# A change to a kernel

A Trainium2 kernel in raw Bass. Each change is traced through the code before it is run; then its result is given, and at the end why.

## The inputs

From the reference program:

~~~python
kernel_name = 'mk_gnn_preln_d1_gnn_r8_34202f'
_drawn_inputs = setup_inputs
def setup_inputs(seed: int=0):
    np.random.seed(seed)
    _w = jnp.asarray
    def _rec_inputs():
        import jax
        import jax.numpy as jnp
        _gk = jax.random.key(seed)
        x = -0.000202 + 1 * jax.random.normal(jax.random.fold_in(_gk, 1), (6250, 128), jnp.float32)
        _s = jax.random.randint(jax.random.fold_in(_gk, 2), (100000,), 0, 6250, jnp.int32)
        _d = jax.random.randint(jax.random.fold_in(_gk, 3), (100000,), 0, 6250, jnp.int32)
        _loop = jnp.arange(6250, dtype=jnp.int32)
        src = jnp.concatenate([_s, _d, _loop])
        dst = jnp.concatenate([_d, _s, _loop])
        _o = jnp.argsort(dst, stable=True)
        src = src[_o]
        dst = dst[_o]
        edge_attr_32 = 0.000103221 + 1.00003 * jax.random.normal(jax.random.fold_in(_gk, 12), (206250, 32), jnp.float32)
        edge_weight = jax.random.uniform(jax.random.fold_in(_gk, 13), (206250,), jnp.float32, 0.0, 1)
        return (x, src, dst, edge_attr_32, edge_weight)
    x, src, dst, edge_attr_32, edge_weight = _rec_inputs()
    def _L0_gnn_setup():
        import jax, jax.numpy as jnp
        import numpy as np
        N_NODES = 6250
        N_EDGES = 200000
        IN_CH = 128
        EDGE_DIM = 32
        OUT_CH = 128
        key = jax.random.key(seed)
        ks = jax.random.split(key, 6)
        x = jax.random.normal(ks[0], (N_NODES, IN_CH), dtype=jnp.float32)
        row = jax.random.randint(ks[1], (N_EDGES,), 0, N_NODES, dtype=jnp.int32)
        col = jax.random.randint(ks[2], (N_EDGES,), 0, N_NODES, dtype=jnp.int32)
        norm = jax.random.uniform(ks[3], (N_EDGES,), dtype=jnp.float32)
        edge_attr = jax.random.normal(ks[4], (N_EDGES, EDGE_DIM), dtype=jnp.float32)
        fan = IN_CH + EDGE_DIM + OUT_CH
        std = jnp.sqrt(6.0 / fan)
        W = jax.random.uniform(ks[5], (IN_CH + EDGE_DIM, OUT_CH), dtype=jnp.float32, minval=-std, maxval=std)
        b = jnp.zeros((OUT_CH,), dtype=jnp.float32)
        return {'x': x, 'row': row, 'col': col, 'norm': norm, 'edge_attr': edge_attr, 'W': W, 'b': b}
    _L0_gnn_all = _L0_gnn_setup()
    _L0_gnn_in = {k: v for k, v in _L0_gnn_all.items() if k in ('W', 'b')}
    del _L0_gnn_all
    return {'x': x, 'src': src, 'dst': dst, 'edge_attr_32': edge_attr_32, 'edge_weight': edge_weight, 'L0_gnn_W': _L0_gnn_in['W'], 'L0_gnn_b': _L0_gnn_in['b']}
def setup_inputs(seed=0):
    import zlib
    import numpy as np
    out = dict(_drawn_inputs(seed))
    spreads = {'L0_gnn_b': (0.0, 0.541)}
    factors = {}
    for name, (base, spread) in spreads.items():
        noise = np.random.default_rng([zlib.crc32(name.encode()), seed]).standard_normal(out[name].shape)
        drawn = base * np.exp(spread * noise) if base else spread * noise
        out[name] = jnp.asarray(drawn.astype(out[name].dtype))
    for name, factor in factors.items():
        out[name] = (out[name] * factor).astype(out[name].dtype)
    return out
~~~

## The kernel

This version passes the check below. Lines that stand in the diff are not repeated here, as marked.

~~~python
from contextlib import ExitStack
import concourse.bass as bass
from concourse import mybir
ALU = mybir.AluOpType
ACT = mybir.ActivationFunctionType
AX = mybir.AxisListType
F32 = mybir.dt.float32
BF16 = mybir.dt.bfloat16
I32 = mybir.dt.int32
P = 128
TRIPLE = 3
CHUNKS = 12
TRIPLES = CHUNKS // TRIPLE
GROUP = CHUNKS * P
SLOTS = 3
TURN = SLOTS * TRIPLES
TABLES = 4
ROWS_RING = 6
LAG = 2
START = 8
NEVER = 8192
def gnn_kernel(nc, x, src, dst, edge_attr, edge_weight, W, b, out):
    N, F = x.shape
    E, D = edge_attr.shape
    WIN = P - D - 1
# ... lines 26 to 34 stand in the diff
    QUAD = 4
    QUADS = -(-NT // QUAD)
    WINDOWS = -(-N // WIN)
# ... lines 38 to 48 stand in the diff
        def sb(name, shape, dt):
            return ctx.enter_context(nc.sbuf_tensor(name, shape, dt))
        def bank(name):
# ... lines 52 to 57 stand in the diff
        slot_nof = sb("slot_nof", [P, WIN], F32)
        power_i = sb("power_i", [P, 1], I32)
        power = power_i[:].bitcast(F32)
        limit = sb("limit", [P, 1], F32)
        part_no = sb("part_no", [P, 1], I32)
        one_row = sb("one_row", [P, 1], F32)
        ramp_i = sb("ramp_i", [1, WINDOWS], I32)
        live = sb("live", [P, 1], F32)
        x_sb = sb("x_sb", [P, NT, F], F32)
        xb_sb = sb("xb_sb", [P, NT, F], F32)
        b_sb = sb("b_sb", [P, F], F32)
# ... lines 69 to 74 stand in the diff
        h_sb = sb("h_sb", [P, NT, F], F32)
# ... lines 76 to 85 stand in the diff
        ends = sb("ends", [DP, 2, 3], I32)
        ends_row = sb("ends_row", [1, 2, NG, 2], I32)
        ends_bc = sb("ends_bc", [P, NG, 2], I32)
        row_min = sb("row_min", [1, NG], I32)
# ... lines 90 to 98 stand in the diff
        dst_sb = sb("dst_sb", [P, SLOTS, CHUNKS], I32)
        w_sb = sb("w_sb", [P, SLOTS, CHUNKS], F32)
        hl_sb = sb("hl_sb", [2, SLOTS, GROUP], BF16)
        G_sb = sb("G_sb", [P, SLOTS, C1], F32)
        q_sb = sb("q_sb", [P, SLOTS, CHUNKS], F32)
        X_sb = sb("X_sb", [P, SLOTS, CHUNKS, P], F32)
        S_sb = sb("S_sb", [P, 2, TRIPLE, P], F32)
        M_sb = sb("M_sb", [P, 2, TRIPLE, P], F32)
        rows_sb = sb("rows_sb", [P, ROWS_RING, TRIPLE, C1], F32)
        later = sb("later", [P, ROWS_RING, TRIPLE], F32)
        index = sb("index", [P, ROWS_RING, TRIPLE], I32)
# ... lines 110 to 117 stand in the diff
        const_set = sem("const_set")
        g_slots_set = sem("g_slots_set")
        x_tail_set = sem("x_tail_set")
        ends_set = sem("ends_set")
        ends_out = sem("ends_out")
        ends_in = sem("ends_in")
        chain = sem("chain")
        passes_set = sem("passes_set")
        high_i_set = sem("high_i_set")
        high_set = sem("high_set")
        low_set = sem("low_set")
# ... lines 129 to 136 stand in the diff
        hT_set = sem("hT_set")
        g_ready = sem("g_ready")
# ... lines 139 to 145 stand in the diff
        same_set = sem("same_set")
        M_ready = sem("M_ready")
        M_set = sem("M_set")
        Y_ready = sem("Y_ready")
        rows_set = sem("rows_set")
        later_set = sem("later_set")
        index_set = sem("index_set")
        sent = sem("sent")
# ... lines 154 to 288 stand in the diff
                act.wait_ge(M_ready, done(t))
                act.wait_ge(Y_ready, done(t - 2))
                act.copy(M_sb[:, u % 2].rearrange("p k c -> p (k c)"), M_ps[u % 2][:, 0:TRIPLE * P]).then_inc(M_set, 1)
            def copy_rows(t, u):
# ... lines 293 to 356 stand in the diff
            def small(ins):
# ... lines 358 to 406 stand in the diff
            small(dve.tensor_tensor(row_max[:], ends_row[:, 1, :, 0], ends_row[:, 1, :, 1], ALU.max))
# ... lines 408 to 425 stand in the diff
                dve.wait_ge(q_set, whole + 1)
            def make_X_S(t, u):
                s, v = u // TRIPLES, u % TRIPLES
                for k in range(TRIPLE * v, TRIPLE * v + TRIPLE):
                    dve.tensor_scalar(X_sb[:, s, k, 0:WIN], slot_nof[:], q_sb[:, s, k:k + 1], w_sb[:, s, k:k + 1], ALU.is_equal, ALU.mult)
                dve.wait_ge(same_row, done(t))
                dve.wait_ge(M_ready, done(t - 2))
                dve.tensor_tensor(S_sb[:, u % 2], bc_ps[u % 2][:, 0:TRIPLE * P].rearrange("p (k c) -> p k c", c=P),
                                  src_sb[:, s, TRIPLE * v:TRIPLE * v + TRIPLE].unsqueeze(2).to_broadcast([P, TRIPLE, P]),
                                  ALU.is_equal).then_inc(same_set, 1)
            def make_index(t, u):
                s, v = u // TRIPLES, u % TRIPLES
                o = u % ROWS_RING
                dve.wait_ge(rows_set, done(t))
# ... lines 440 to 486 stand in the diff
                pe.wait_ge(h_set, q + 1)
                if q >= 2:
                    pe.wait_ge(hT_set, q - 1)
                for t in range(n):
                    last = pe.transpose(bc_ps[q % 2][:, t * P:(t + 1) * P], h_sb[:, q * QUAD + t, :], ident[:])
                last.then_inc(hT_ready, 1)
                if q >= 1:
                    project(q - 1)
            project(QUADS - 1)
            pe.sem_inc(same_row, START)
# ... lines 497 to 506 stand in the diff
            def sum_same(t, u):
                s, v = u // TRIPLES, u % TRIPLES
                pe.wait_ge(same_set, done(t))
                pe.wait_ge(M_set, done(t - 2))
# ... lines 511 to 536 stand in the diff
    import numpy as _np
    import concourse.bacc as _bacc
    from concourse import mybir as _mybir
    from concourse.bass_utils import run_bass_kernel_spmd as _run
    nc = _bacc.Bacc("TRN2", target_bir_lowering=False, num_devices=1)
    arrays, args = {}, []
    for name in _INS:
        a = _np.ascontiguousarray(inputs[name])
        arrays[f"in_{name}_dram"] = a
        args.append(nc.dram_tensor(f"in_{name}_dram", a.shape, _mybir.dt.from_np(a.dtype), kind="ExternalInput").ap())
    for i, (shape, dtype) in enumerate(_OUTS):
        dt = _mybir.dt.from_np(_np.dtype(dtype))
        args.append(nc.dram_tensor(f"out_{i}_dram", shape, dt, kind="ExternalOutput").ap())
    gnn_kernel(nc, *args)
    r = _run(nc, [arrays], core_ids=[0])
    return r.results[0]["out_0_dram"]
~~~

## The check

Each version is built for the chip and then run in the instruction-level simulator with its race detector on. The run must end, and the outputs must be finite and agree with the reference within bounds. A version can fail by a data race, a semaphore race, a deadlock, NaN or inf, wrong values, a read of memory that it has not written, or a refusal by the build. The simulator fills memory that was never written with NaN and refuses most reads of bytes that still belong to an earlier tile.

## Change 1, to the kernel above

~~~diff
--- before.py
+++ after.py
@@ -26,9 +26,10 @@
     ONE = WIN
     NG = -(-E // (GROUP * SLOTS)) * SLOTS
     TURNS = NG // SLOTS
-    PAD = NG * GROUP - E
-    TAIL = E - GROUP
     FULL = (NG - 1) * GROUP
+    SHORT = -(-(E - FULL) // P)
+    SPAN = SHORT * P
+    PAD = FULL + SPAN - E
     NT = -(-N // P)
     NF = N // P
     NR = N - NF * P
@@ -38,11 +39,12 @@
     G_ROWS = (NT + 1) * P
     G_ALL = -(-(N + WINDOWS * WIN) // P) * P
     C1 = F + 1
-    assert F == P and D == 32 and 0 <= PAD < GROUP and CHUNKS * SLOTS % TABLES == 0 and TURN % ROWS_RING == 0
+    assert F == P and D == 32 and 0 < SHORT <= CHUNKS and SPAN <= E and TURNS > 2
+    assert CHUNKS * SLOTS % TABLES == 0 and TURN % ROWS_RING == 0
     tables = [nc.dram_tensor(f"table{r}", (N, F), F32).ap() for r in range(TABLES)]
     g_dram = nc.dram_tensor("g_rows", (G_ALL, F), F32).ap()
-    w_dram = nc.dram_tensor("weights_padded", (NG * GROUP,), F32).ap()
-    hl_dram = nc.dram_tensor("src_high_low", (2, NG * GROUP), BF16).ap()
+    w_last = nc.dram_tensor("weights_of_last_group", (SPAN,), F32).ap()
+    hl_dram = nc.dram_tensor("src_high_low", (2, FULL + SPAN), BF16).ap()
     ends_dram = nc.dram_tensor("group_ends", (2, 2 * NG), I32).ap()
     ctx = ExitStack()
     with ctx:
@@ -52,6 +54,9 @@
             return ctx.enter_context(nc.psum_tensor(name, [P, 512], F32))
         def sem(name):
             return ctx.enter_context(nc.semaphore(name))
+        cuts = [0, 4, 16, 32, NF]
+        STEP = 6
+        parts = [(t, min(t + STEP, NF), P) for t in range(0, NF, STEP)] + [(NF, NF + 1, NR)]
         ident = sb("ident", [P, P], F32)
         ones2 = sb("ones2", [2, P], BF16)
         slot_no = sb("slot_no", [P, WIN], I32)
@@ -69,6 +74,7 @@
         wx_sb = sb("wx_sb", [F, F], F32)
         stats = sb("stats", [P, NT, 6], F32)
         mv = sb("mv", [P, NT, 2], F32)
+        minus_mean = sb("minus_mean", [P, NT], F32)
         var_eps = sb("var_eps", [P, NT], F32)
         sigma = sb("sigma", [P, NT], F32)
         rstd = sb("rstd", [P, NT], F32)
@@ -76,10 +82,11 @@
         hT_sb = sb("hT_sb", [P, 2, QUAD, P], F32)
         g_sb = sb("g_sb", [P, NT + 1, F], F32)
         zeros = sb("zeros", [P, N // 2], F32)
-        src_all = sb("src_all", [P, NG * CHUNKS], I32)
-        high_i = sb("high_i", [P, NG * CHUNKS], I32)
-        high = sb("high", [P, NG * CHUNKS], BF16)
-        low = sb("low", [P, NG * CHUNKS], BF16)
+        SRC_ROW = (FULL + SPAN) // P
+        src_all = sb("src_all", [P, SRC_ROW], I32)
+        high_i = sb("high_i", [P, SRC_ROW], I32)
+        high = sb("high", [P, SRC_ROW], BF16)
+        low = sb("low", [P, SRC_ROW], BF16)
         HALF = GROUP // 2
         DP = 2 * NG // 3
         dst_all = sb("dst_all", [DP, 3, HALF], I32)
@@ -90,9 +97,9 @@
         row_max = sb("row_max", [1, NG], I32)
         row_span = sb("row_span", [1, NG], I32)
         widest = sb("widest", [1, 1], F32)
-        more = sb("more", [1, WINDOWS], F32)
-        more_n = sb("more_n", [1, 1], F32)
-        passes_i = sb("passes_i", [1, 1], I32)
+        wider = sb("wider", [1, WINDOWS], F32)
+        wider_n = sb("wider_n", [1, 1], F32)
+        more_i = sb("more_i", [1, 1], I32)
         win_base = sb("win_base", [P, NG], F32)
         ea_sb = sb("ea_sb", [P, SLOTS, CHUNKS, D], F32)
         src_sb = sb("src_sb", [P, SLOTS, CHUNKS], I32)
@@ -110,8 +117,12 @@
         bc_ps = [bank(f"bc_ps{i}") for i in range(2)]
         M_ps = [bank(f"M_ps{i}") for i in range(2)]
         Y_ps = [bank(f"Y_ps{i}") for i in range(2)]
+        g_ps = M_ps + Y_ps
+        G_BANKS = len(g_ps)
         x_in = [sem(f"x_in{i}") for i in range(4)]
-        w_in = sem("w_in")
+        wx_in = sem("wx_in")
+        we_in = sem("we_in")
+        b_in = sem("b_in")
         dst_in = sem("dst_in")
         src_in = sem("src_in")
         zeros_set = sem("zeros_set")
@@ -129,8 +140,10 @@
         hl_out = sem("hl_out")
         w_out = sem("w_out")
         x_bias_set = sem("x_bias_set")
+        slots_set = sem("slots_set")
         table_set = [sem(f"table_set{r}") for r in range(TABLES)]
-        stat_set = sem("stat_set")
+        mean_set = sem("mean_set")
+        var_set = sem("var_set")
         h_set = sem("h_set")
         sigma_set = sem("sigma_set")
         hT_ready = sem("hT_ready")
@@ -139,7 +152,8 @@
         g_set = sem("g_set")
         g_out = sem("g_out")
         past_out = sem("past_out")
-        group_in = [sem(f"group_in{s}") for s in range(SLOTS)]
+        edges_in = [sem(f"edges_in{s}") for s in range(SLOTS)]
+        window_in = [sem(f"window_in{s}") for s in range(SLOTS)]
         slot_taken = sem("slot_taken")
         q_set = sem("q_set")
         same_row = sem("same_row")
@@ -154,135 +168,189 @@
         table_done = [sem(f"table_done{r}") for r in range(TABLES)]
         live_cleared = sem("live_cleared")
         windows_moved = sem("windows_moved")
-        added = sem("added")
-        sum_in = [sem(f"sum_in{i}") for i in range(2)]
+        pass_begun = sem("pass_begun")
+        tables_over = sem("tables_over")
+        last_in = sem("last_in")
+        sum_in = [sem(f"sum_in{i}") for i in range(len(parts))]
         sum_set = sem("sum_set")
         sum_chain = sem("sum_chain")
-        sum_out = [sem(f"sum_out{i}") for i in range(2)]
+        sum_out = sem("sum_out")
+        CONSTS = 6
+        ALL_CONSTS = CONSTS + 2
+        def part_of(t):
+            return max(i for i in range(4) if cuts[i] <= t)
         def done(t):
             return t + 1 + START
-        def all_turns(eng, turn, before_more=None):
+        def adds(r, kind, c=SLOTS * CHUNKS):
+            ring = TABLES if kind == "middle" else TABLES - 1
+            if kind == "last":
+                c = min(c, (SLOTS - 1) * CHUNKS + SHORT)
+            return len(range(r, c, ring)) if r < ring else 0
+        def added(r, p, i, kind, c):
+            a_pass = (TURNS - 1) * adds(r, "middle") + adds(r, "last")
+            if kind == "first":
+                return adds(r, kind, c)
+            return p * a_pass + i * adds(r, "middle") + (adds(r, "first") - adds(r, "middle") + adds(r, kind, c))
+        def all_turns(eng, turn, after_first=None, before_more=None, next_pass=None):
             eng.wait_ge(passes_set, 1)
-            passes = eng.value_load(passes_i[0:1, 0:1], min_val=1, max_val=WINDOWS)
-            turn(0, 0, 0, True)
-            with eng.Fori(1, TURNS) as i:
-                turn(0, i, i, False)
-            with eng.If(passes > 1):
+            more = eng.value_load(more_i[0:1, 0:1], min_val=0, max_val=WINDOWS - 1)
+            turn(0, 0, 0, "first")
+            if after_first:
+                after_first()
+            with eng.Fori(1, TURNS - 1) as i:
+                turn(0, i, i, "middle")
+            with eng.If(more > 0):
                 if before_more:
                     before_more()
-                with eng.Fori(1, passes) as p:
-                    with eng.Fori(0, TURNS) as i:
-                        turn(p, p * TURNS + i, i, False)
-            return passes
+                with eng.Fori(0, more) as p:
+                    turn(p, p * TURNS + (TURNS - 1), TURNS - 1, "last")
+                    if next_pass:
+                        next_pass(p + 1)
+                    with eng.Fori(0, TURNS - 1) as i:
+                        turn(p + 1, p * TURNS + i + TURNS, i, "middle")
+            turn(more, more * TURNS + (TURNS - 1), TURNS - 1, "last")
+            return more
         block = ctx.enter_context(nc.Block())
-        cuts = [0, 12, 24, 36, NF]
-        STEP = 7
-        steps = [(t, min(t + STEP, NF)) for t in range(0, NF, STEP)]
         def rows_of(a, t0, t1):
             return a[t0 * P:t1 * P, :].rearrange("(t p) f -> p t f", p=P)
-        acc_in = [[x_sb[:, 0:STEP], x_sb[:, STEP:2 * STEP], x_sb[:, 2 * STEP:3 * STEP], x_sb[:, 3 * STEP:4 * STEP]],
-                  [h_sb[:, 0:STEP], h_sb[:, STEP:2 * STEP], h_sb[:, 2 * STEP:3 * STEP], h_sb[:, 3 * STEP:4 * STEP]]]
-        parts = [(t0, t1, P) for t0, t1 in steps] + [(NF, NF + 1, NR)]
-        def final_loads(sp):
-            for i, (t0, t1, np_) in enumerate(parts):
-                if i >= 2:
-                    sp.wait_ge(sum_out[i % 2], 16 * (i // 2))
-                for r in range(TABLES):
-                    to = acc_in[i % 2][r][0:np_, 0:t1 - t0, :]
-                    of = rows_of(tables[r], t0, t1) if np_ == P else tables[r][NF * P:N, :]
-                    sp.dma_start(to if np_ == P else to[:, 0, :], of).then_inc(sum_in[i % 2], 16)
+        acc_in = [h_sb, xb_sb, g_sb, x_sb]
+        LAST = TABLES - 1
+        def load_part(sp, r, part, loaded):
+            t0, t1, np_ = part
+            to = acc_in[r][0:np_, t0:t1, :]
+            if np_ == P:
+                sp.dma_start(to, rows_of(tables[r], t0, t1)).then_inc(loaded, 16)
+            else:
+                sp.dma_start(to[:, 0, :], tables[r][NF * P:N, :]).then_inc(loaded, 16)
+        def clear_table(eng, r, half):
+            flat = tables[r].rearrange("n f -> (n f)").rearrange("(p h c) -> h p c", p=P, h=2)
+            eng.dma_start(flat[half], zeros[:]).then_inc(table_set[r], 16)
         @block.sync
         def _(sp):
-            x_tiles = x[0:NF * P, :].rearrange("(t p) f -> p t f", p=P)
             for i in range(4):
-                sp.dma_start(x_sb[:, cuts[i]:cuts[i + 1], :], x_tiles[:, cuts[i]:cuts[i + 1], :]).then_inc(x_in[i], 16)
+                sp.dma_start(x_sb[:, cuts[i]:cuts[i + 1], :], rows_of(x, cuts[i], cuts[i + 1])).then_inc(x_in[i], 16)
+                if i == 0:
+                    sp.dma_start(wx_sb[:], W[0:F, :]).then_inc(wx_in, 16)
             sp.wait_ge(x_tail_set, 1)
             sp.dma_start(x_sb[0:NR, NF, :], x[NF * P:N, :]).then_inc(x_in[3], 16)
-            sp.dma_start(wx_sb[:], W[0:F, :]).then_inc(w_in, 16)
+            sp.wait_ge(g_slots_set, 1)
+            for s in range(SLOTS):
+                sp.dma_start(G_sb[WIN + 1:P, s, 0:F], W[F:F + D, :]).then_inc(we_in, 16)
+            sp.wait_ge(zeros_set, 1)
+            clear_table(sp, 1, 0)
             sp.wait_ge(ends_set, 1)
             for a in range(2):
                 sp.dma_start(ends_dram[a, :].rearrange("(p s) -> p s", s=3), ends[:, a, :]).then_inc(ends_out, 16)
             sp.wait_ge(ends_out, 32)
             sp.dma_start(ends_row[:].rearrange("o a g h -> o (a g h)"), ends_dram.rearrange("a g -> (a g)")[None, :]).then_inc(ends_in, 16)
             sp.dma_start(ends_bc[:].rearrange("p g h -> p (g h)"), ends_dram[0, :].partition_broadcast(P)).then_inc(ends_in, 16)
+            clear_table(sp, 1, 1)
+            def store_g(i):
+                t0, t1 = cuts[i], cuts[i + 1] if i < 3 else NT + 1
+                sp.wait_ge(g_set, min(-(-t1 // QUAD), QUADS))
+                sp.dma_start(rows_of(g_dram, t0, t1), g_sb[:, t0:t1, :]).then_inc(g_out, 16)
+            store_g(0)
+            store_g(1)
             sp.wait_ge(high_set, 1)
             sp.wait_ge(low_set, 1)
             for r, part in enumerate((high, low)):
                 sp.dma_start(hl_dram[r, :].rearrange("(p c) -> p c", p=P), part[:]).then_inc(hl_out, 16)
-            sp.wait_ge(g_slots_set, 1)
-            for s in range(SLOTS):
-                sp.dma_start(G_sb[WIN + 1:P, s, 0:F], W[F:F + D, :]).then_inc(w_in, 16)
-            for i in range(4):
-                t0, t1 = cuts[i], cuts[i + 1] if i < 3 else NT + 1
-                sp.wait_ge(g_set, min(-(-t1 // QUAD), QUADS))
-                sp.dma_start(g_dram[t0 * P:t1 * P, :].rearrange("(t p) f -> p t f", p=P), g_sb[:, t0:t1, :]).then_inc(g_out, 16)
-            sp.wait_ge(w_out, 48)
-            sp.wait_ge(hl_out, 32)
-            sp.wait_ge(g_out, 64)
-            def turn(p, n, i, first):
+            clear_table(sp, 2, 0)
+            sp.wait_ge(x_bias_set, 1)
+            sp.dma_start(rows_of(tables[0], 0, NF), xb_sb[:, 0:NF, :]).then_inc(table_set[0], 16)
+            sp.dma_start(tables[0][NF * P:N, :], xb_sb[0:NR, NF, :]).then_inc(table_set[0], 16)
+            store_g(2)
+            store_g(3)
+            def load_edges(s, group, short):
+                k = SHORT if short else CHUNKS
+                e0 = E - SPAN if short else group * GROUP
+                sp.dma_start(hl_sb[:, s, :].rearrange("r (p k) -> r p k", k=CHUNKS)[:, :, 0:k] if short else hl_sb[:, s, :],
+                             hl_dram[:, FULL:FULL + SPAN].rearrange("r (p k) -> r p k", k=k) if short
+                             else hl_dram[:, bass.ds(e0, GROUP)]).then_inc(edges_in[s], 16)
+                for to, of in ((src_sb, src), (dst_sb, dst), (w_sb, edge_weight)):
+                    some = w_last[:] if short and of is edge_weight else of[bass.ds(e0, k * P)]
+                    sp.dma_start(to[:, s, 0:k], some.rearrange("(p k) -> p k", p=P)).then_inc(edges_in[s], 16)
+                sp.dma_start(ea_sb[:, s, 0:k, :], edge_attr[bass.ds(e0, k * P), :].rearrange("(p k) d -> p k d", p=P)).then_inc(edges_in[s], 16)
+            def load_window(s, group, p):
+                base = sp.value_load(row_min[0:1, bass.ds(group, 1)], min_val=0, max_val=N - 1)
+                sp.dma_start(G_sb[0:WIN, s, 0:F], g_dram[bass.ds(base + p * WIN, WIN), :]).then_inc(window_in[s], 16)
+            def turn(p, n, i, kind):
+                if kind == "first":
+                    sp.wait_ge(hl_out, 32)
+                    sp.wait_ge(w_out, 32)
+                    for s in range(SLOTS):
+                        load_edges(s, s, False)
+                    sp.wait_ge(g_out, 64)
+                    for s in range(SLOTS):
+                        load_window(s, s, 0)
+                    return
                 for s in range(SLOTS):
                     group = i * SLOTS + s
-                    whole = n * SLOTS + s
-                    if s == SLOTS - 1 and not first:
-                        over = (i // (TURNS - 1)) * PAD
-                        e0 = nc.s_assert_within(group * GROUP - over, 0, TAIL)
-                    else:
-                        e0 = group * GROUP
-                    sp.wait_ge(index_set, done(whole * TRIPLES - SLOTS * TRIPLES + TRIPLES - 1))
+                    sp.wait_ge(index_set, done(n * TURN - TURN + s * TRIPLES + TRIPLES - 1))
                     sp.sem_inc(slot_taken, 1)
-                    sp.dma_start(hl_sb[:, s, :], hl_dram[:, bass.ds(group * GROUP, GROUP)]).then_inc(group_in[s], 16)
-                    for to, of in ((src_sb, src), (dst_sb, dst), (w_sb, w_dram)):
-                        at = e0 if of is not w_dram else group * GROUP
-                        sp.dma_start(to[:, s, :], of[bass.ds(at, GROUP)].rearrange("(p k) -> p k", p=P)).then_inc(group_in[s], 16)
-                    sp.dma_start(ea_sb[:, s, :, :], edge_attr[bass.ds(e0, GROUP), :].rearrange("(p k) d -> p k d", p=P)).then_inc(group_in[s], 16)
-                    base = sp.value_load(row_min[0:1, bass.ds(group, 1)], min_val=0, max_val=N - 1)
-                    sp.dma_start(G_sb[0:WIN, s, 0:F], g_dram[bass.ds(base + p * WIN, WIN), :]).then_inc(group_in[s], 16)
+                    load_edges(s, group, kind == "last" and s == SLOTS - 1)
+                    load_window(s, group, p)
+            def after_first():
+                for half in range(2):
+                    clear_table(sp, LAST, half)
             def clear_past_end():
                 most = zeros.shape[1] // F
                 cut = [*range(G_ROWS, G_ALL, most * P), G_ALL]
                 for a0, a1 in zip(cut, cut[1:]):
                     sp.dma_start(g_dram[a0:a1, :].rearrange("(p c) f -> p (c f)", p=P), zeros[:, 0:(a1 - a0) // P * F]).then_inc(past_out, 16)
                 sp.wait_ge(past_out, 16 * (len(cut) - 1))
-            all_turns(sp, turn, clear_past_end)
-            sp.wait_ge(added, 1)
-            final_loads(sp)
+            more = all_turns(sp, turn, after_first, clear_past_end)
+            for r in (LAST, *range(LAST)):
+                sp.wait_ge(table_done[r], added(r, more, TURNS - 1, "last", SLOTS * CHUNKS) * 16)
+                sp.sem_inc(tables_over, 1)
+                if r == LAST:
+                    for part in ((0, NF, P), parts[-1]):
+                        load_part(sp, r, part, last_in)
+            for part, loaded in zip(parts, sum_in):
+                for r in range(LAST):
+                    load_part(sp, r, part, loaded)
         @block.scalar
         def _(act):
             flat = dst_all[:].rearrange("p s c -> p (s c)")
             row = 3 * HALF
             most = 80
+            act.dma_start(b_sb[:], b.partition_broadcast(P)).then_inc(b_in, 16)
             act.dma_start(flat[0:most, :], dst[0:most * row].rearrange("(p c) -> p c", c=row)).then_inc(dst_in, 16)
             act.dma_start(flat[most:DP - 1, :], dst[most * row:(DP - 1) * row].rearrange("(p c) -> p c", c=row)).then_inc(dst_in, 16)
             act.dma_start(flat[DP - 1:DP, 0:HALF], dst[None, (DP - 1) * row:FULL]).then_inc(dst_in, 16)
-            act.dma_start(flat[DP - 1:DP, HALF:row], dst[None, TAIL:E]).then_inc(dst_in, 16)
-            row = NG * CHUNKS
+            act.dma_start(flat[DP - 1:DP, HALF:row], dst[None, E - GROUP:E]).then_inc(dst_in, 16)
+            row = SRC_ROW
             most = 112
             act.dma_start(src_all[0:most, :], src[0:most * row].rearrange("(p c) -> p c", c=row)).then_inc(src_in, 16)
             act.dma_start(src_all[most:P - 1, :], src[most * row:(P - 1) * row].rearrange("(p c) -> p c", c=row)).then_inc(src_in, 16)
-            act.dma_start(src_all[P - 1:P, 0:row - GROUP], src[None, (P - 1) * row:FULL]).then_inc(src_in, 16)
-            act.dma_start(src_all[P - 1:P, row - GROUP:row], src[None, TAIL:E]).then_inc(src_in, 16)
-            act.dma_start(b_sb[:], b.partition_broadcast(P)).then_inc(w_in, 16)
-            act.dma_start(w_dram[0:FULL].rearrange("(p c) -> p c", p=P), edge_weight[0:FULL].rearrange("(p c) -> p c", p=P)).then_inc(w_out, 16)
-            act.dma_start(w_dram[None, FULL + PAD:NG * GROUP], edge_weight[None, FULL:E]).then_inc(w_out, 16)
+            act.dma_start(src_all[P - 1:P, 0:row - SPAN], src[None, (P - 1) * row:FULL]).then_inc(src_in, 16)
+            act.dma_start(src_all[P - 1:P, row - SPAN:row], src[None, E - SPAN:E]).then_inc(src_in, 16)
+            act.dma_start(w_last[None, PAD:SPAN], edge_weight[None, FULL:E]).then_inc(w_out, 16)
             act.wait_ge(zeros_set, 1)
-            act.dma_start(w_dram[None, FULL:FULL + PAD], zeros[0:1, 0:PAD]).then_inc(w_out, 16)
-            for r in range(1, TABLES):
-                for half in range(2):
-                    act.dma_start(tables[r].rearrange("n f -> (n f)").rearrange("(p h c) -> h p c", p=P, h=2)[half], zeros[:]).then_inc(table_set[r], 16)
-            act.wait_ge(src_in, 64)
-            act.wait_ge(high_i_set, 1)
-            act.copy(high[:], high_i[:]).then_inc(high_set, 1)
-            for q in range(QUADS):
+            act.dma_start(w_last[None, 0:PAD], zeros[0:1, 0:PAD]).then_inc(w_out, 16)
+            def make_h(q):
+                t0, t1 = q * QUAD, min(q * QUAD + QUAD, NT)
+                act.wait_ge(mean_set, part_of(t0) + 1)
+                for t in range(t0, t1):
+                    last = act.activation(h_sb[:, t, :], x_sb[:, t, :], ACT.Relu, bias=minus_mean[:, t:t + 1])
+                last.then_inc(h_set, 1)
+            def copy_hT(q):
                 n = min(QUAD, NT - q * QUAD)
-                act.wait_ge(h_set, q + 1)
-                act.sqrt(sigma[:, q * QUAD:q * QUAD + n], var_eps[:, q * QUAD:q * QUAD + n]).then_inc(sigma_set, 1)
                 act.wait_ge(hT_ready, q + 1)
                 if q >= 2:
                     act.wait_ge(g_ready, q - 1)
                 act.copy(hT_sb[:, q % 2, 0:n, :], bc_ps[q % 2][:, 0:n * P].rearrange("p (t c) -> p t c", c=P)).then_inc(hT_set, 1)
-            act.wait_ge(x_bias_set, 1)
-            act.dma_start(rows_of(tables[0], 0, NF), xb_sb[:, 0:NF, :]).then_inc(table_set[0], 16)
-            act.dma_start(tables[0][NF * P:N, :], xb_sb[0:NR, NF, :]).then_inc(table_set[0], 16)
+            for q in range(QUADS):
+                if q == G_BANKS:
+                    act.wait_ge(var_set, 1)
+                    act.sqrt(sigma[:], var_eps[:]).then_inc(sigma_set, 1)
+                if q == QUADS // 2:
+                    act.wait_ge(high_i_set, 1)
+                    act.copy(high[:], high_i[:]).then_inc(high_set, 1)
+                make_h(q)
+                if q >= 1:
+                    copy_hT(q - 1)
+            copy_hT(QUADS - 1)
             act.sem_inc(M_set, START)
             act.sem_inc(rows_set, START)
             def copy_M(t, u):
@@ -293,64 +361,72 @@
                 act.wait_ge(Y_ready, done(t))
                 act.wait_ge(sent, done(t - ROWS_RING + 2))
                 act.copy(rows_sb[:, u % ROWS_RING].rearrange("p k c -> p (k c)"), Y_ps[u % 2][:, 0:TRIPLE * C1]).then_inc(rows_set, 1)
-            def turn(p, n, i, first):
+            def turn(p, n, i, kind):
                 for u in range(TURN):
                     t = n * TURN + u
                     copy_M(t, u)
-                    if not (first and u == 0):
+                    if not (kind == "first" and u == 0):
                         copy_rows(t - 1, (u - 1) % TURN)
-            passes = all_turns(act, turn)
-            copy_rows(passes * (TURNS * TURN) - 1, TURN - 1)
+            more = all_turns(act, turn)
+            copy_rows(more * (TURNS * TURN) + (TURNS * TURN - 1), TURN - 1)
             for i, (t0, t1, np_) in enumerate(parts):
                 act.wait_ge(sum_set, i + 1)
-                of = acc_in[i % 2][0][0:np_, 0:t1 - t0, :]
-                to = rows_of(out, t0, t1) if np_ == P else out[NF * P:N, :]
-                act.dma_start(to, of if np_ == P else of[:, 0, :]).then_inc(sum_out[i % 2], 16)
-            for i in range(2):
-                act.wait_ge(sum_out[i], 16 * ((len(parts) + 1 - i) // 2))
+                of = acc_in[LAST][0:np_, t0:t1, :]
+                if np_ == P:
+                    act.dma_start(rows_of(out, t0, t1), of).then_inc(sum_out, 16)
+                else:
+                    act.dma_start(out[NF * P:N, :], of[:, 0, :]).then_inc(sum_out, 16)
+            act.wait_ge(sum_out, 16 * len(parts))
         @block.gpsimd
         def _(pool):
             pool.memset(x_sb[:, NF, :], 0.0).then_inc(x_tail_set, 1)
             pool.memset(ident[:], 0.0).then_inc(const_set, 1)
-            pool.wait_ge(const_set, 1)
-            pool.affine_select(out=ident[:], in_=ident[:], compare_op=ALU.not_equal, fill=1.0, base=0, pattern=[[-1, P]], channel_multiplier=1).then_inc(const_set, 1)
-            pool.memset(ones2[:], 1.0).then_inc(const_set, 1)
             pool.iota(slot_no[:], [[1, WIN]], base=0, channel_multiplier=0).then_inc(const_set, 1)
             pool.iota(power_i[:], [[1, 1]], base=(127 + 63) << 23, channel_multiplier=-(1 << 23)).then_inc(const_set, 1)
             pool.iota(part_no[:], [[1, 1]], base=0, channel_multiplier=1).then_inc(const_set, 1)
             pool.iota(ramp_i[:], [[WIN, WINDOWS]], base=WIN, channel_multiplier=0).then_inc(const_set, 1)
             pool.memset(live[:], 1.0).then_inc(const_set, 1)
             pool.memset(G_sb[:], 0.0).then_inc(g_slots_set, 1)
+            pool.wait_ge(const_set, CONSTS)
+            pool.affine_select(out=ident[:], in_=ident[:], compare_op=ALU.not_equal, fill=1.0, base=0, pattern=[[-1, P]], channel_multiplier=1).then_inc(const_set, 1)
+            pool.memset(ones2[:], 1.0).then_inc(const_set, 1)
+            pool.memset(zeros[:], 0.0).then_inc(zeros_set, 1)
             pool.memset(g_sb[:, NT, :], 0.0).then_inc(g_slots_set, 1)
-            pool.wait_ge(w_in, 80)
+            pool.wait_ge(b_in, 16)
             for i in range(4):
                 pool.wait_ge(x_in[i], 16 + 16 * (i == 3))
                 t0, t1 = cuts[i], cuts[i + 1] + (i == 3)
                 last = pool.tensor_tensor(xb_sb[:, t0:t1, :], x_sb[:, t0:t1, :], b_sb[:].unsqueeze(1).to_broadcast([P, t1 - t0, F]), ALU.add)
             last.then_inc(x_bias_set, 1)
             pool.sem_inc(sent, START)
-            for r in range(TABLES):
-                pool.wait_ge(table_set[r], 32)
             bound = pool.alloc_register("last_row")
-            def turn(p, n, i, first):
+            def turn(p, n, i, kind):
                 for u in range(TURN):
                     t = n * TURN + u
+                    if kind == "last" and u * TRIPLE >= (SLOTS - 1) * CHUNKS + SHORT:
+                        pool.wait_ge(index_set, done(t))
+                        pool.sem_inc(sent, 1)
+                        continue
                     for k in range(TRIPLE):
                         c = u * TRIPLE + k
-                        r = c % TABLES
-                        before = n * (TURN * TRIPLE // TABLES) + c // TABLES
-                        pool.wait_ge(table_done[r], before * 16)
+                        if kind == "last" and c >= (SLOTS - 1) * CHUNKS + SHORT:
+                            break
+                        r = c % (TABLES if kind == "middle" else LAST)
+                        if kind == "first" and c < LAST:
+                            pool.wait_ge(table_set[r], 32)
+                        else:
+                            pool.wait_ge(table_done[r], added(r, p, i, kind, c) * 16)
                         if k == 0:
                             pool.wait_ge(index_set, done(t))
+                        over = k == TRIPLE - 1 or (kind == "last" and c == (SLOTS - 1) * CHUNKS + SHORT - 1)
                         pool.reg_alu(bound, pool.zero_reg, N - 1, ALU.add)
                         pool.indirect_dma_start(
                             tables[r], bass.IndirectOffsetOnAxis(index[:, u % ROWS_RING, k:k + 1], 0),
                             rows_sb[:, u % ROWS_RING, k, 0:F], None, bounds_check=bound, oob_is_err=False,
-                            compute_op=ALU.add, engine_sem=sent if k == TRIPLE - 1 else None).then_inc(table_done[r], 16)
-            passes = all_turns(pool, turn)
-            for r in range(TABLES):
-                pool.wait_ge(table_done[r], passes * (TURNS * TURN * TRIPLE // TABLES * 16))
-            pool.sem_inc(added, 1)
+                            compute_op=ALU.add, engine_sem=sent if over else None).then_inc(table_done[r], 16)
+            def after_first():
+                pool.wait_ge(table_set[LAST], 32)
+            all_turns(pool, turn, after_first)
         @block.vector
         def _(dve):
             steps_done = [0]
@@ -358,49 +434,45 @@
                 steps_done[0] += 1
                 ins.then_inc(chain, 1)
                 dve.wait_ge(chain, steps_done[0])
-            dve.memset(zeros[:], 0.0).then_inc(zeros_set, 1)
-            dve.wait_ge(dst_in, 64)
-            dve.tensor_reduce(ends[:, 0, :], dst_all[:], AX.X, ALU.min)
-            dve.tensor_reduce(ends[:, 1, :], dst_all[:], AX.X, ALU.max).then_inc(ends_set, 1)
-            dve.wait_ge(src_in, 64)
-            dve.tensor_scalar(high_i[:], src_all[:], -P, None, ALU.bitwise_and).then_inc(high_i_set, 1)
-            dve.wait_ge(high_i_set, 1)
-            dve.tensor_tensor(low[:], src_all[:], high_i[:], ALU.subtract).then_inc(low_set, 1)
-            dve.wait_ge(const_set, 8)
+            dve.wait_ge(const_set, CONSTS)
             dve.tensor_copy(slot_nof[:], slot_no[:])
             dve.tensor_scalar(limit[:], power, 2.5, None, ALU.mult)
             small(dve.tensor_scalar(one_row[:], part_no[:], float(ONE), None, ALU.is_equal))
-            dve.wait_ge(g_slots_set, 2)
-            for s in range(SLOTS):
-                for k in range(CHUNKS):
-                    dve.tensor_copy(X_sb[:, s, k, ONE:ONE + 1], power)
-                last = dve.tensor_copy(G_sb[:, s, F:C1], one_row[:])
-            small(last)
+            dve.wait_ge(g_slots_set, 1)
+            dve.tensor_copy(X_sb[:, :, :, ONE].rearrange("p s k -> p (s k)"), power.to_broadcast([P, SLOTS * CHUNKS]))
+            dve.tensor_copy(G_sb[:, :, F], one_row[:].to_broadcast([P, SLOTS])).then_inc(slots_set, 1)
+            for i in range(4):
+                dve.wait_ge(x_in[i], 16 + 16 * (i == 3))
+                tiles = range(cuts[i], cuts[i + 1] + (i == 3))
+                for t in tiles:
+                    last = dve.bn_stats(stats[:, t, :], x_sb[:, t, :])
+                small(last)
+                for t in tiles:
+                    last = dve.bn_aggr(mv[:, t, :], stats[:, t, :])
+                small(last)
+                dve.tensor_scalar(minus_mean[:, tiles[0]:tiles[-1] + 1], mv[:, tiles[0]:tiles[-1] + 1, 0], -1.0, None, ALU.mult).then_inc(mean_set, 1)
+            dve.tensor_scalar(var_eps[:], mv[:, :, 1], 1e-5, None, ALU.add).then_inc(var_set, 1)
+            def least_and_greatest():
+                dve.wait_ge(dst_in, 64)
+                dve.tensor_reduce(ends[:, 0, :], dst_all[:], AX.X, ALU.min)
+                dve.tensor_reduce(ends[:, 1, :], dst_all[:], AX.X, ALU.max).then_inc(ends_set, 1)
+            def high_and_low():
+                dve.wait_ge(src_in, 64)
+                dve.tensor_scalar(high_i[:], src_all[:], -P, None, ALU.bitwise_and).then_inc(high_i_set, 1)
+                dve.wait_ge(high_i_set, 1)
+                dve.tensor_tensor(low[:], src_all[:], high_i[:], ALU.subtract).then_inc(low_set, 1)
             def scale_g(q):
                 n = min(QUAD, NT - q * QUAD)
                 t0 = q * QUAD
-                dve.wait_ge(sigma_set, q + 1)
-                small(dve.reciprocal(rstd[:, t0:t0 + n], sigma[:, t0:t0 + n]))
                 dve.wait_ge(g_ready, q + 1)
-                dve.tensor_tensor(g_sb[:, t0:t0 + n, :], M_ps[q % 2][:, 0:n * P].rearrange("p (t c) -> p t c", c=P),
+                dve.tensor_tensor(g_sb[:, t0:t0 + n, :], g_ps[q % G_BANKS][:, 0:n * P].rearrange("p (t c) -> p t c", c=P),
                                   rstd[:, t0:t0 + n].unsqueeze(2).to_broadcast([P, n, F]), ALU.mult).then_inc(g_set, 1)
+            high_and_low()
+            dve.wait_ge(sigma_set, 1)
+            small(dve.reciprocal(rstd[:], sigma[:]))
             for q in range(QUADS):
-                t0, t1 = q * QUAD, min(q * QUAD + QUAD, NT)
-                i = [j for j in range(4) if cuts[j] <= t0 < cuts[j + 1] + (j == 3)][0]
-                dve.wait_ge(x_in[i], 16 + 16 * (i == 3))
-                for t in range(t0, t1):
-                    last = dve.bn_stats(stats[:, t, :], x_sb[:, t, :])
-                small(last)
-                for t in range(t0, t1):
-                    last = dve.bn_aggr(mv[:, t, :], stats[:, t, :])
-                small(last)
-                dve.tensor_scalar(var_eps[:, t0:t1], mv[:, t0:t1, 1], 1e-5, None, ALU.add)
-                for t in range(t0, t1):
-                    last = dve.tensor_scalar(h_sb[:, t, :], x_sb[:, t, :], mv[:, t, 0:1], 0.0, ALU.subtract, ALU.max)
-                last.then_inc(h_set, 1)
-                if q >= 2:
-                    scale_g(q - 2)
-            for q in range(QUADS - 2, QUADS):
+                if q == G_BANKS:
+                    least_and_greatest()
                 scale_g(q)
             dve.wait_ge(ends_in, 32)
             dve.tensor_tensor(row_min[:], ends_row[:, 0, :, 0], ends_row[:, 0, :, 1], ALU.min)
@@ -408,18 +480,16 @@
             dve.tensor_tensor(win_base[:], ends_bc[:, :, 0], ends_bc[:, :, 1], ALU.min)
             small(dve.tensor_tensor(row_span[:], row_max[:], row_min[:], ALU.subtract))
             small(dve.tensor_reduce(widest[:], row_span[:], AX.X, ALU.max))
-            small(dve.tensor_scalar(more[:], ramp_i[:], widest[:, 0:1], None, ALU.is_le))
-            small(dve.tensor_reduce(more_n[:], more[:], AX.X, ALU.add))
-            dve.tensor_scalar(passes_i[:], more_n[:], 1.0, None, ALU.add).then_inc(passes_set, 1)
+            small(dve.tensor_scalar(wider[:], ramp_i[:], widest[:, 0:1], None, ALU.is_le))
+            small(dve.tensor_reduce(wider_n[:], wider[:], AX.X, ALU.add))
+            dve.tensor_copy(more_i[:], wider_n[:]).then_inc(passes_set, 1)
             dve.sem_inc(same_set, START)
             dve.sem_inc(index_set, START)
             dve.sem_inc(later_set, START)
             def prepare(p, i, n, s):
                 group = i * SLOTS + s
                 whole = n * SLOTS + s
-                if s == 0:
-                    dve.wait_ge(windows_moved, p)
-                dve.wait_ge(group_in[s], (n + 1) * (6 * 16))
+                dve.wait_ge(edges_in[s], (n + 1) * (5 * 16))
                 dve.tensor_scalar(q_sb[:, s, :], dst_sb[:, s, :], win_base[:, bass.ds(group, 1)], None, ALU.subtract).then_inc(q_set, 1)
                 dve.scalar_tensor_tensor(X_sb[:, s, :, WIN + 1:P], ea_sb[:, s, :, :], live[:, 0:1],
                                          w_sb[:, s, :].unsqueeze(2).to_broadcast([P, CHUNKS, D]), ALU.mult, ALU.mult)
@@ -440,47 +510,42 @@
                 dve.tensor_scalar(later[:, o, :], rows_sb[:, o, :, F], limit[:, 0:1], float(NEVER), ALU.is_gt, ALU.mult).then_inc(later_set, 1)
                 dve.wait_ge(later_set, done(t))
                 dve.tensor_tensor(index[:, o, :], later[:, o, :], src_sb[:, s, TRIPLE * v:TRIPLE * v + TRIPLE], ALU.add).then_inc(index_set, 1)
-            def turn(p, n, i, first):
+            def turn(p, n, i, kind):
                 for u in range(TURN):
                     t = n * TURN + u
                     if u % TRIPLES == 0:
                         prepare(p, i, n, u // TRIPLES)
                     make_X_S(t, u)
-                    if not (first and u < LAG):
+                    if not (kind == "first" and u < LAG):
                         make_index(t - LAG, (u - LAG) % TURN)
-            dve.wait_ge(passes_set, 1)
-            passes = dve.value_load(passes_i[0:1, 0:1], min_val=1, max_val=WINDOWS)
-            turn(0, 0, 0, True)
-            with dve.Fori(1, TURNS) as i:
-                turn(0, i, i, False)
-            with dve.If(passes > 1):
-                with dve.Fori(1, passes) as p:
-                    dve.memset(live[:], 0.0).then_inc(live_cleared, 1)
-                    dve.wait_ge(live_cleared, p)
-                    dve.tensor_scalar(win_base[:], win_base[:], float(WIN), None, ALU.add).then_inc(windows_moved, 1)
-                    with dve.Fori(0, TURNS) as i:
-                        turn(p, p * TURNS + i, i, False)
+            def next_pass(p):
+                dve.memset(live[:], 0.0).then_inc(live_cleared, 1)
+                dve.wait_ge(live_cleared, p)
+                dve.tensor_scalar(win_base[:], win_base[:], float(WIN), None, ALU.add).then_inc(windows_moved, 1)
+                dve.wait_ge(windows_moved, p)
+                dve.sem_inc(pass_begun, 1)
+            more = all_turns(dve, turn, next_pass=next_pass)
             for u in range(TURN - LAG, TURN):
-                make_index(passes * (TURNS * TURN) - TURN + u, u)
+                make_index(more * (TURNS * TURN) + (TURNS * TURN - TURN + u), u)
+            dve.wait_ge(last_in, 32)
             for i, (t0, t1, np_) in enumerate(parts):
-                n = t1 - t0
-                dve.wait_ge(sum_in[i % 2], 16 * TABLES * (i // 2 + 1))
-                acc = [a[0:np_, 0:n, :] for a in acc_in[i % 2]]
-                for r in range(1, TABLES - 1):
-                    dve.tensor_tensor(acc[0], acc[0], acc[r], ALU.add).then_inc(sum_chain, 1)
-                    dve.wait_ge(sum_chain, i * (TABLES - 2) + r)
-                dve.tensor_tensor(acc[0], acc[0], acc[TABLES - 1], ALU.add).then_inc(sum_set, 1)
+                dve.wait_ge(sum_in[i], 16 * LAST)
+                acc = [a[0:np_, t0:t1, :] for a in acc_in]
+                for r in range(LAST - 1):
+                    dve.tensor_tensor(acc[LAST], acc[LAST], acc[r], ALU.add).then_inc(sum_chain, 1)
+                    dve.wait_ge(sum_chain, i * (LAST - 1) + r + 1)
+                dve.tensor_tensor(acc[LAST], acc[LAST], acc[LAST - 1], ALU.add).then_inc(sum_set, 1)
         @block.tensor
         def _(pe):
-            pe.wait_ge(const_set, 8)
-            pe.wait_ge(w_in, 80)
+            pe.wait_ge(const_set, ALL_CONSTS)
+            pe.wait_ge(wx_in, 16)
             def project(q):
                 n = min(QUAD, NT - q * QUAD)
                 pe.wait_ge(hT_set, q + 1)
-                if q >= 2:
-                    pe.wait_ge(g_set, q - 1)
+                if q >= G_BANKS:
+                    pe.wait_ge(g_set, q - G_BANKS + 1)
                 for t in range(n):
-                    last = pe.matmul(M_ps[q % 2][:, t * P:(t + 1) * P], hT_sb[:, q % 2, t, :], wx_sb[:], start=True, stop=True)
+                    last = pe.matmul(g_ps[q % G_BANKS][:, t * P:(t + 1) * P], hT_sb[:, q % 2, t, :], wx_sb[:], start=True, stop=True)
                 last.then_inc(g_ready, 1)
             for q in range(QUADS):
                 n = min(QUAD, NT - q * QUAD)
@@ -497,10 +562,12 @@
             pe.sem_inc(M_ready, START)
             pe.sem_inc(Y_ready, START)
             pe.wait_ge(g_set, QUADS)
+            pe.wait_ge(slots_set, 1)
+            pe.wait_ge(we_in, 16 * SLOTS)
             def spread(t, u, n):
                 s, v = u // TRIPLES, u % TRIPLES
                 if v == 0:
-                    pe.wait_ge(group_in[s], (n + 1) * (6 * 16))
+                    pe.wait_ge(edges_in[s], (n + 1) * (5 * 16))
                 pe.wait_ge(same_set, done(t - 2))
                 hl = hl_sb[:, s, :].rearrange("r (p k) -> r k p", k=CHUNKS)[:, TRIPLE * v:TRIPLE * v + TRIPLE, :]
                 pe.matmul(bc_ps[u % 2][:, 0:TRIPLE * P].rearrange("p (k c) -> p k c", c=P), ones2[:], hl, start=True, stop=True).then_inc(same_row, 1)
@@ -511,26 +578,29 @@
                 for k in range(TRIPLE):
                     last = pe.matmul(M_ps[u % 2][:, k * P:(k + 1) * P], X_sb[:, s, TRIPLE * v + k, :], S_sb[:, u % 2, k, :], start=True, stop=True)
                 last.then_inc(M_ready, 1)
-            def messages(t, u):
+            def messages(t, u, n):
                 s = u // TRIPLES
+                if u % TRIPLES == 0:
+                    pe.wait_ge(window_in[s], (n + 1) * 16)
                 pe.wait_ge(M_set, done(t))
                 pe.wait_ge(rows_set, done(t - 2))
                 for k in range(TRIPLE):
                     last = pe.matmul(Y_ps[u % 2][:, k * C1:(k + 1) * C1], M_sb[:, u % 2, k, :], G_sb[:, s, :], start=True, stop=True)
                 last.then_inc(Y_ready, 1)
-            def turn(p, n, i, first):
+            def turn(p, n, i, kind):
                 for u in range(TURN):
                     t = n * TURN + u
                     spread(t, u, n)
-                    if not (first and u < 1):
+                    if not (kind == "first" and u < 1):
                         sum_same(t - 1, (u - 1) % TURN)
-                    if not (first and u < 2):
-                        messages(t - 2, (u - 2) % TURN)
-            passes = all_turns(pe, turn)
-            end = passes * (TURNS * TURN)
-            sum_same(end - 1, TURN - 1)
-            messages(end - 2, TURN - 2)
-            messages(end - 1, TURN - 1)
+                    if not (kind == "first" and u < 2):
+                        messages(t - 2, (u - 2) % TURN, n - (u < 2))
+            more = all_turns(pe, turn)
+            n = more * TURNS + (TURNS - 1)
+            t = n * TURN + (TURN - 1)
+            sum_same(t, TURN - 1)
+            messages(t - 1, TURN - 2, n)
+            messages(t, TURN - 1, n)
 _INS = ["x", "src", "dst", "edge_attr_32", "edge_weight", "L0_gnn_W", "L0_gnn_b"]
 _OUTS = [((6250, 128), "float32")]
 def kernel(**inputs):
~~~

### Trace

1. Hunks in order.
- Constants: SHORT and SPAN are new, PAD is redefined; `w_dram` becomes `w_last`; `hl_dram` becomes shorter.
- New names: `cuts`, `STEP`, `parts`, `minus_mean`, `SRC_ROW`, `wider`, `more_i`, and `g_ps` over four banks.
- Semaphores: `w_in` is split into `wx_in`, `we_in`, `b_in`; `stat_set` into `mean_set`, `var_set`; `group_in` into `edges_in`, `window_in`. `slots_set`, `tables_over`, `last_in` and others are new.
- `all_turns` gets the kinds first, middle and last; `added` counts adds per table.
- SP: table clears move here, partial group loads are new, and the final loads are rewritten. ACT: `h` is made here, and the clear loop is removed.
- Pool: `zeros` memset, per-table waits, a ring of 3 or 4 tables. DVE: statistics per cut, reordered prologue. PE: four projection banks, and a window wait in `messages`.

2. Sizes. E=206250 and NG=135, so TURNS=45 and FULL=134*1536=205824. The remainder is 426, SHORT=4, SPAN=512, PAD=86. SRC_ROW=206336/128=1612. The last row of `src_all` starts at 127*1612=204724, so FULL leaves 1100=1612-512 entries: both tail DMAs fit. `w_last[None, PAD:SPAN]` has 426 elements, equal to E-FULL. `dst_all` keeps E-GROUP:E for its last half row of 1536 elements. The shapes agree.

3. Are the constants ordered? Pool increments `const_set` six times (ident memset, four iotas, live memset), waits `CONSTS`=6, and then adds affine_select and ones2, making 8. DVE reads slot_no, power and part_no after 6, and PE reads ident and ones2 after 8. DVE writes column ONE of `X_sb` from power, and column F of `G_sb` after `g_slots_set` 1. PE later waits `slots_set` 1. `G_sb` rows 96 to 127, columns 0:F, come from SP after the same memset and touch no byte of column F.

4. Does the store of `g_sb` tile 49 follow its memset? DVE no longer waits for `g_slots_set` 2. SP waits `x_bias_set` before `store_g(3)`, and that increment sits on a Pool instruction issued behind the memset. The Trainium skill's GPSIMD page says each core starts an instruction only after its share of the one before, and completion needs all eight cores. The memset is therefore over by then.

5. Statistics. For cut 0 (tiles 0-3), bn_stats, a chain wait, bn_aggr, a chain wait, then minus_mean increments `mean_set`. ACT quad 0 waits part_of(0)+1=1, quad 4 (tile 16) waits 3, and quad 12 (tile 48) waits 4. Quads never straddle a cut, since every cut is a multiple of 4. `var_eps` reads all of `mv` after the last chain wait.

6. Could the prologue lock? ACT at q=4 has issued make_h(0..3) and copy_hT(0..2), then waits `var_set`, which DVE gives after loads alone. DVE then runs high_and_low (needs `src_in` 64: four ACT DMAs, present) and waits `sigma_set`. PE project(4) waits `g_set` 1, which comes from scale_g(0) needing only `g_ready` 1. After scale_g(3), DVE waits `dst_in` 64 and increments `ends_set`, which releases SP. ACT's high copy at q=6 waits `high_i_set`, already given. SP's store_g(0) needs `g_set` 1 and store_g(1) needs 4. Nothing loops here.

7. Each wait on `table_set` is now set against its increments, because the ACT loop that cleared both halves of tables 1, 2 and 3 is gone. `clear_table` issues one DMA for one half and increments by 16. The calls printed are:
- `clear_table(sp, 1, 0)` after zeros_set, and `clear_table(sp, 1, 1)` after the ends loads: table 1 reaches 32.
- `clear_table(sp, 2, 0)` after the hl stores: table 2 reaches 16.
- `after_first` on SP, both halves of LAST=3: table 3 reaches 32.
- Table 0: two stores from `xb_sb`, 32.
Is there a `clear_table(sp, 2, 1)`? After `clear_table(sp, 2, 0)` come the `x_bias_set` wait, two table 0 stores, store_g(2), store_g(3) and the turns. ACT issues only b, dst, src, `w_last` and output DMAs; Pool, DVE and PE issue none that touches `table_set`. The helper is new, so any call would stand among the added lines. None does.

8. Who waits for it? Pool in turn "first": u=0, k=0 gives c=0, r=0, wait 32, met. k=1 gives r=1, wait 32, met. k=2 gives c=2 and r=2%3=2, and `if kind == "first" and c < LAST: pool.wait_ge(table_set[r], 32)` applies. `table_set[2]` stops at 16, so this wait is never met.

9. What follows from Pool stopping there? `sent` is incremented only by the k=2 add, so it stays at START=8. ACT's copy_rows(4) waits `sent` for done(4-6+2)=done(0)=9 and stops. DVE's make_index(4) waits `rows_set` 13, which stays at 12. SP in the first middle turn waits `index_set` for done(3)=12, which DVE does reach with indices 0-3, so it loads slot 0 and then stops at done(7)=16. PE runs out of `rows_set`. Every engine ends blocked, and no other instruction can raise `table_set[2]`.

10. The remaining places, briefly. Edge loads are five DMAs, matching `(n + 1) * (5 * 16)`. In the short group, chunks 4 to 11 of slot 2 hold older finite data, and Pool breaks at c>=28, so they are not added. For `added`, the middle first trip with i=1 at r=0 gives 9 + 12-12+0=12, equal to adds(0,"first")=12 over 36 chunks on three tables. The final loads into `x_sb` follow `g_set` 13 and `x_bias_set` on SP, so all earlier readers are over. No earlier race appears in the prologue.

11. Weighing. The missing second half of table 2 stalls Pool on every schedule, at its third scatter, before any output is stored. The missing clear would also leave unwritten memory, but the wait blocks the access first. The forecast is a hang on `table_set[2]`.

Verdict before the run: it deadlocks (chance of passing: 2 in 100).

### Result

The version deadlocked.

~~~text
DeadlockException: Deadlock detected!
simulate(): machine quiescent with 11 timeline(s) still parked — deadlock:
  The program has branches, so an instruction said to be still to come may never run.
  Core 0: PL is stuck at I-1393 (RegisterAlu, just before kernel.py:423): table_set2 (Sem127) is 16 and must be >= 32. Everything found on this core that adds to it has run; SP I-80 (DMACopy, kernel.py:227) is the last in program order.
  Core 0: PE is stuck at I-3845 (EventSemaphore, just before kernel.py:579): same_set (Sem148) is 15 and must be >= 16. DVE I-2704 (TensorTensor, kernel.py:503) would add 1, but comes 6 instructions after I-2696, where DVE is stuck; 52 more instructions would add to it.
  Core 0: DVE is stuck at I-2696 (TensorScalarPtr, kernel.py:510): rows_set (Sem152) is 12 and must be >= 13. ACT I-814 (TensorCopy, kernel.py:363) would add 1, but ACT is stuck at it; 55 more instructions would add to it.
  Core 0: ACT is stuck at I-814 (TensorCopy, kernel.py:363): sent (Sem155) is 8 and must be >= 9. PL I-1394 (D
~~~

## Trying a fix

Steps 7 and 8 already found this fault: `table_set2` is 16 and must be >= 32, PL stands at that wait, and SP I-80, `clear_table(sp, 2, 0)`, is the last increment. A repair must clear table 2's other half. The printed message is cut within PL I-1394.

~~~diff
--- before.py
+++ after.py
@@ -257,4 +257,5 @@
                 sp.dma_start(hl_dram[r, :].rearrange("(p c) -> p c", p=P), part[:]).then_inc(hl_out, 16)
             clear_table(sp, 2, 0)
+            clear_table(sp, 2, 1)
             sp.wait_ge(x_bias_set, 1)
             sp.dma_start(rows_of(tables[0], 0, NF), xb_sb[:, 0:NF, :]).then_inc(table_set[0], 16)
~~~

The added DMA writes the untouched half of table 2 from `zeros`, whose memset SP has already waited for, and brings `table_set[2]` to 32. Tables 0, 1 and 3 already reach 32. The main risk lies in turns that the hang hid, above all the last one, where `pool.sem_inc(sent, 1)` replaces a scatter's increment. The counts of `added`, recounted over the kinds, agree, so a pass is likely. Chance of passing: 90 in 100.

The patched version failed with a semaphore race.

~~~text
SemaphoreRace: Pool (I-2437) increments semaphore 155:sent from 546 to 547 and is not ordered after Activation (I-1329)'s wait for it >= 544, which can be met by Pool (I-2403) (incremented it to 544) and also by this update: on hardware the wait may pass after either.
~~~

### A second try, on top of the first

The `table_set` hang is gone; a fault that it hid now shows. With START=8 and 540 triples, 544 is done(535), the wait of the last `copy_rows(539)`, and 546 to 547 is u=10 of the last turn, t=538. There the change's `pool.sem_inc(sent, 1)` stands in for a scatter. Its `index_set` wait needs `copy_rows(538)`, whose own wait is 543, so the increment is not ordered after the wait for 544. Nor does Pool's program order put it after the counted increments: those come through `engine_sem` of scatters, and a sequencer increment does not wait for them to complete. The repair can supply that order. Pool waiting for `sent` to reach done(t - 1) does so at the increment itself, for u=10 and u=11 alike.

~~~diff
--- before.py
+++ after.py
@@ -407,4 +407,5 @@
                     if kind == "last" and u * TRIPLE >= (SLOTS - 1) * CHUNKS + SHORT:
                         pool.wait_ge(index_set, done(t))
+                        pool.wait_ge(sent, done(t - 1))
                         pool.sem_inc(sent, 1)
                         continue
~~~

At u=10 the new wait asks for 546, which the scatters up to u=9 supply, since `over` also marks c=27. At u=11 it asks for 547, which Pool itself has just given. Neither waits on later work, so no new deadlock arises. The increments then follow every counted one. What remains is the final summing, where another hidden fault could still appear, but its counts of three loads a part agree. Chance of passing: 88 in 100.

The patched version passed the check.

The last run passed and confirms both patches on these inputs; the patched version was not run on a chip. The wait cures the `sent` fault: Pool counts the scatters' increments before it adds its own. It gives up Pool running ahead of those completions. At u=11 it adds no order beyond that of u=10, so by the code a wait at u=10 alone would serve too (not run). With 540 triples `more` is 0, so the further-pass path stays untested.

## Why change 1 failed

The first deciding rule, from the code and confirmed by the first message, is that a wait for 32 needs increments that add up to 32, here two of 16. Before the change the ACT loop over both halves of tables 1 to 3 supplied them. Adding the second call is a cure: it also writes the half of table 2 that nothing had zeroed.

The second rule concerns a wait for at least a count. An increment that the wait did not count is safe when it is ordered after the wait, or after the increments that the wait counted; ordered after neither, it races if the wait can also be met by it. Before the change every triple raised `sent` through a scatter's `engine_sem`, so Pool made no bare increment in its turns.

A chip would hang on the first fault too (not run): the Trainium skill's page on debugging hangs lists an unsatisfiable semaphore wait as a cause.

The trace in hindsight. The forecast was right about the first fault. Steps 7 and 8 decided it by listing each `clear_table` call against the wait for 32.
Step 1 is false in listing `cuts`, `STEP` and `parts` as new names: the removed lines define all three, and the change moves them and alters their values.
Step 2 is false in "last half row of 1536 elements". A row of `dst_all` has 3 * 768 = 2304 elements, so 1536 is its last two thirds; the shapes still agree.
Step 6 is false in "after loads alone": DVE first waits for `const_set` and `g_slots_set` from Pool as well. Pool gives both without waiting for another engine, so nothing loops.
Step 9 is false in "PE runs out of `rows_set`". PE stops earlier, at sum_same(7), because DVE has made S for t = 0 to 6 only. Its "only by the k=2 add" holds in the turns before the last one; in the last turn the add of c=27, at k=0, and `pool.sem_inc(sent, 1)` raise `sent` as well.
Step 10 is false in "9 + 12-12+0=12". That sum is 9; the code gives 9 + 12 - 9 + 0 = 12, because adds(0,"middle") is 9.
Step 10 also looked at the short group only for which chunks are added. It did not ask how `pool.sem_inc(sent, 1)` is ordered against the scatters before it, and the second run failed there.

To carry over. When a loop that clears several buffers and increments their semaphores is split into separate calls, list the calls per buffer and half, and compare each total with the wait that consumes it. When a bare increment replaces one made by an engine instruction, check each wait for at least a count that does not count it: if the wait can also be met by the increment, the increment must be ordered after that wait, or after the increments that the wait counted.
